# A change to a kernel

A Trainium2 kernel in Tile for eight cores. Each change is traced through the code before it is run; then its result is given, and at the end why.

## The inputs

From the reference program:

~~~python
kernel_name = 'mk_early_fusion_d1_tok_img1024_r4_a6e3a4'
~~~

The reference program's inputs, by name, type and shape, before any split over the cores:

~~~text
x: bfloat16 [32, 3, 96, 96]
txt: bfloat16 [32, 77, 256]
L0_tok_W: bfloat16 [256, 768]
L0_tok_b: bfloat16 [256]
L0_tok_cls_token: bfloat16 [1, 1, 256]
L0_tok_pos_enc: bfloat16 [1, 37, 256]
L0_attn_Wq: bfloat16 [256, 1024]
L0_attn_Wk: bfloat16 [256, 1024]
L0_attn_Wv: bfloat16 [256, 1024]
L0_attn_Wo: bfloat16 [1024, 256]
L0_ffn_router_w: bfloat16 [256, 8]
L0_ffn_router_b: bfloat16 [8]
L0_ffn_w1: bfloat16 [8, 256, 1024]
L0_ffn_b1: bfloat16 [8, 1024]
L0_ffn_w2: bfloat16 [8, 1024, 256]
L0_ffn_b2: bfloat16 [8, 256]
~~~

## The kernel

This version passes the check below.

~~~python
from concourse import mybir
import concourse.bass as bass
from concourse.libnrt import get_dma_mask_from_physical, logical_to_physical_core_id
A = mybir.ActivationFunctionType
ALU = mybir.AluOpType
AX = mybir.AxisListType
BF = mybir.dt.bfloat16
F16 = mybir.dt.float16
F32 = mybir.dt.float32
I32 = mybir.dt.int32
S = 114
NB = 4
D = 256
NE = 8
CAP = 570
SL = 128
SHIFT = 64
NEG = -1e30
def input_shard_spec():
    return {}
def kernel(tc, ins, outs):
    nc = tc.nc
    out = outs[0]
    PS = bass.MemoryType.PSUM
    groups = [list(range(8))]
    with tc.tile_pool(name="wt", bufs=1) as wp, tc.tile_pool(name="work", bufs=2) as kp:
        pools = [None]
        early = tc.tile_pool(name="early", bufs=1)
        fp = early.__enter__()
        def psum(shape, dt, tag):
            return pools[0].tile(shape, dt, tag=tag, name=tag, bufs={"mm": 2, "sc": 2, "ao": 2, "p1": 4, "po": 2}[tag])
        front = tc.tile_pool(name="psa", bufs=2, space=PS)
        pools[0] = front.__enter__()
        wtok = fp.tile([128, 2, 768], BF, name="wtok")
        nc.scalar.dma_start(out=wtok[:], in_=ins["L0_tok_W"].rearrange("(k p) f -> p k f", p=128))
        pid = nc.sync.partition_id()
        X = ins["x"].rearrange("b ch (nh p) w -> ch b p nh w", p=16)
        xs = fp.tile([48, NB, 6, 96], BF, name="xs")
        def load_x(eng, reg, j):
            for ch in range(3):
                eng.dma_start(
                    out=xs[ch * 16 : ch * 16 + 16, j],
                    in_=X[ch, bass.ds(reg + 8 * j, 1)].rearrange("o p n w -> (o p) n w"),
                )
        base = fp.tile([S, NB, D], BF, name="base")
        gpid = nc.gpsimd.partition_id()
        T = ins["txt"].rearrange("(j c) t d -> c t j d", c=8)
        pos = ins["L0_tok_pos_enc"].rearrange("o t d -> (o t) d")
        nc.scalar.dma_start(out=base[0:37], in_=pos.unsqueeze(1).to_broadcast([37, NB, D]))
        cb = wp.tile([2, D], BF, name="cb")
        wqk = wp.tile([128, 2, 2, 1024], BF, name="wqk")
        wv = wp.tile([128, 2, 1024], BF, name="wv")
        wo = wp.tile([128, 8, D], BF, name="wo")
        load_x(nc.sync, pid, 0)
        load_x(nc.sync, pid, 1)
        nc.sync.dma_start(out=wqk[:, 0], in_=ins["L0_attn_Wq"].rearrange("(k p) f -> p k f", p=128))
        load_x(nc.sync, pid, 2)
        nc.sync.dma_start(out=wqk[:, 1], in_=ins["L0_attn_Wk"].rearrange("(k p) f -> p k f", p=128))
        load_x(nc.sync, pid, 3)
        nc.sync.dma_start(out=wv[:], in_=ins["L0_attn_Wv"].rearrange("(k p) f -> p k f", p=128))
        nc.sync.dma_start(out=wo[:], in_=ins["L0_attn_Wo"].rearrange("(k p) f -> p k f", p=128))
        rwb = wp.tile([128, 2, NE], BF, name="rwb")
        nc.sync.dma_start(out=rwb[:], in_=ins["L0_ffn_router_w"].rearrange("(k p) e -> p k e", p=128))
        rbb = wp.tile([128, NE], BF, name="rbb")
        nc.sync.dma_start(out=rbb[:], in_=ins["L0_ffn_router_b"][:].unsqueeze(0).to_broadcast([128, NE]))
        b1r = wp.tile([64, 128], BF, name="b1r")
        nc.sync.dma_start(out=b1r[:], in_=ins["L0_ffn_b1"].rearrange("e (h p) -> (e h) p", p=128))
        b2r = wp.tile([128, D], BF, name="b2r")
        w1 = wp.tile([128, NE, 2, 1024], BF, name="w1")
        w2 = wp.tile([128, NE, 8, D], BF, name="w2")
        for e in range(NE):
            nc.sync.dma_start(out=w1[:, e], in_=ins["L0_ffn_w1"][e].rearrange("(k p) h -> p k h", p=128))
            nc.sync.dma_start(out=w2[:, e], in_=ins["L0_ffn_w2"][e].rearrange("(h p) d -> p h d", p=128))
        nc.scalar.preload_act_table_set("natural_log_exp_and_others")
        warm = wp.tile([128, 512], BF, name="warm")
        nc.vector.memset(warm[:], 0.0)
        idb = wp.tile([128, 128], BF, name="idb")
        xp = fp.tile([112, NB, 8, 37], BF, name="xp")
        WT = fp.tile([112, 8, D], BF, name="WT")
        idh = wp.tile([128, 128], F16, name="idh")
        idf = wp.tile([128, 128], F32, name="idf")
        ind = wp.tile([2, S], BF, name="ind")
        epst = wp.tile([128, 1], F32, name="epst")
        twot = wp.tile([128, 1], F32, name="twot")
        U = wp.tile([S, S], BF, name="U")
        ones = wp.tile([128, 128], BF, name="ones")
        xnT = wp.tile([128, 2, NB, 128], F16, name="xnT")
        oT = wp.tile([128, 8, NB, 128], F16, name="oT")
        qk = [wp.tile([128, 2, 2, 128], F16, name=f"qk{i}") for i in range(3)]
        pr = [wp.tile([S, 2, 2, 128], F16, name=f"pr{i}") for i in range(4)]
        v = wp.tile([S, NB, 16, 65], F16, name="v")
        gvT = wp.tile([128, NB, 128], F16, name="gvT")
        nc.vector.memset(WT[32:64], 0.0)
        nc.vector.memset(xp[32:64], 0.0)
        nc.vector.memset(xp[0:48, :, :, 0:1], 0.0)
        nc.vector.memset(xp[64:112, :, :, 0:1], 0.0)
        nc.vector.memset(epst[:], 1e-5)
        nc.vector.memset(twot[:], 2.0)
        with tc.manual_schedule(engines={mybir.EngineType.Pool}):
            nc.gpsimd.memset(b2r[:], 0.0)
            nc.gpsimd.memset(idb[:], 1.0)
            nc.gpsimd.affine_select(out=idb[:], in_=idb[:], pattern=[[-1, 128]], compare_op=ALU.is_equal, fill=0.0, base=0, channel_multiplier=1)
            nc.gpsimd.dma_start(out=base[37:S], in_=T[bass.ds(gpid, 1)].rearrange("o t j d -> (o t) j d"))
            nc.gpsimd.dma_start(out=cb[0:1], in_=ins["L0_tok_cls_token"].rearrange("a b d -> (a b) d"))
            nc.gpsimd.dma_start(out=cb[1:2], in_=ins["L0_tok_b"][:].unsqueeze(0))
            nc.gpsimd.memset(ind[:], 1.0)
            nc.gpsimd.affine_select(out=ind[:], in_=ind[:], pattern=[[-1, S]], compare_op=ALU.is_ge, fill=0.0, base=0, channel_multiplier=36)
            nc.gpsimd.affine_select(out=ind[:], in_=ind[:], pattern=[[1, S]], compare_op=ALU.is_ge, fill=0.0, base=0, channel_multiplier=-1)
            nc.gpsimd.memset(xnT[:, :, :, S:128], 0.0)
            for t in qk + pr:
                nc.gpsimd.memset(t[:, :, :, S:128], 0.0)
            nc.gpsimd.memset(v[:, :, :, 64:65], 1.0)
        nc.vector.tensor_copy(idh[:], idb[:])
        nc.vector.tensor_copy(idf[:], idb[:])
        for i in range(2):
            pwm = psum([128, 512], F32, "sc")
            for q in range(4):
                nc.tensor.matmul(pwm[:], lhsT=warm[:, 0:128], rhs=warm[:], start=True, stop=True)
        nc.sync.dma_start(out=b2r[0:NE], in_=ins["L0_ffn_b2"][:])
        for half in range(2):
            for q in range(4):
                pw = psum([48, 2, D], BF, "mm" if q % 2 else "sc")
                for i in range(2):
                    p2 = half * 8 + q * 2 + i
                    for db in range(2):
                        nc.tensor.transpose(
                            pw[:, i, db * 128 : db * 128 + 128],
                            wtok[:, db].rearrange("p (c e) -> p e c", e=16)[:, p2],
                            idb[:],
                        )
                [nc.vector.tensor_copy, nc.scalar.copy][q % 2](WT[half * SHIFT : half * SHIFT + 48, q * 2 : q * 2 + 2], pw[:])
        r1 = wp.tile([S, NB, D], F32, name="r1")
        mvs = wp.tile([S, 2, NB, 2], F32, name="mvs")
        rss = wp.tile([S, 2, NB], F32, name="rss")
        def ln_stats(src, which, b):
            st = kp.tile([S, 6], F32, name="st", bufs=4)
            nc.vector.bn_stats(st[:], src)
            mv, rs = mvs[:, which, b], rss[:, which, b : b + 1]
            nc.vector.bn_aggr(mv, st[:])
            nc.scalar.activation(rs, mv[:, 1:2], A.Ln, bias=epst[0:S])
            nc.scalar.activation(rs, rs, A.Exp, scale=-0.5)
            return mv, rs
        for b in range(NB):
            for half in range(2):
                cp = nc.vector.tensor_copy(
                    xp[half * SHIFT : half * SHIFT + 48, b, :, 1:37].rearrange("p e (h w) -> p h w e", h=6),
                    xs[:, b].rearrange("p h (w e) -> p h w e", e=16)[:, :, :, half * 8 : half * 8 + 8],
                )
                tc.keep_in_program_order(cp)
        for b in range(NB):
            ph = psum([S, D], F32, "sc")
            nc.tensor.matmul(ph[:], lhsT=idb[0:S, 0:S], rhs=base[:, b], start=True, stop=False)
            for q in range(8):
                nc.tensor.matmul(ph[0:37], lhsT=xp[:, b, q], rhs=WT[:, q], start=False, stop=False)
            nc.tensor.matmul(ph[:], lhsT=ind[:], rhs=cb[:], start=False, stop=True)
            mv, rs = ln_stats(ph[:], 0, b)
            xn = kp.tile([S, D], F16, name="xn")
            nc.vector.tensor_scalar(out=xn[:], in0=ph[:], scalar1=mv[:, 0:1], scalar2=rs, op0=ALU.subtract, op1=ALU.mult)
            rp = kp.tile([S, 1], F32, name="rp")
            nc.vector.tensor_scalar(out=rp[:], in0=rs, scalar1=1.0, scalar2=None, op0=ALU.add)
            nm = kp.tile([S, 1], F32, name="nm")
            nc.vector.scalar_tensor_tensor(out=nm[:], in0=mv[:, 0:1], scalar=-1.0, in1=rs, op0=ALU.mult, op1=ALU.mult)
            pt = psum([128, 2, S], F16, "ao")
            for k in range(2):
                nc.tensor.transpose(pt[:, k], xn[:, k * 128 : k * 128 + 128], idh[0:S, 0:S])
            nc.vector.tensor_copy(xnT[:, :, b, 0:S], pt[:])
            nc.scalar.activation(r1[:, b], ph[:], A.Identity, bias=nm[:], scale=rp[:])
        early.__exit__(None, None, None)
        late = tc.tile_pool(name="late", bufs=1)
        bp = late.__enter__()
        iot = wp.tile([S, SL, 4], F16, name="iot")
        idx = wp.tile([128, 128], F32, name="idx")
        pv8 = wp.tile([128, 8], F32, name="pv8")
        pv = wp.tile([128, 1], F32, name="pv")
        indt = wp.tile([S, NB, 32], BF, name="indt")
        wsel = wp.tile([32, NB, 128], BF, name="wsel")
        prow = wp.tile([32, NB], F32, name="prow")
        rbf = wp.tile([128, NE], F32, name="rbf")
        rwf = wp.tile([128, 2, NE], F32, name="rwf")
        cm = wp.tile([128, NE], F32, name="cm")
        b1T = wp.tile([128, 64], F32, name="b1T")
        idg = bp.tile([S, NE, NB, S + 1], F16, name="idg")
        PT = bp.tile([128, NE, NB, 128], F16, name="PT")
        def late_constants():
            nc.gpsimd.memset(ones[:], 1.0)
            nc.gpsimd.memset(U[:], 1.0)
            nc.gpsimd.affine_select(out=U[:], in_=U[:], pattern=[[1, S]], compare_op=ALU.is_ge, fill=0.0, base=0, channel_multiplier=-1)
            nc.gpsimd.memset(oT[:, :, :, S:128], 0.0)
            nc.gpsimd.memset(gvT[:], 0.0)
            nc.gpsimd.iota(iot[:], pattern=[[1, SL], [0, 4]], base=1, channel_multiplier=0, allow_small_or_imprecise_dtypes=True)
            nc.gpsimd.iota(pv8[:], pattern=[[1, 8]], base=0, channel_multiplier=0, allow_small_or_imprecise_dtypes=True)
            nc.gpsimd.tensor_copy(pv[:], pv8[:, bass.ds(gpid, 1)])
            nc.gpsimd.iota(idx[:].rearrange("p (b q) -> p b q", b=NB), pattern=[[-8, NB], [1, 32]], base=0, channel_multiplier=0, allow_small_or_imprecise_dtypes=True)
            nc.gpsimd.tensor_scalar(out=indt[:].rearrange("p b q -> p (b q)"), in0=idx[0:S], scalar1=pv[0:S], scalar2=None, op0=ALU.is_equal)
            nc.gpsimd.iota(prow[:], pattern=[[-8, NB]], base=0, channel_multiplier=1, allow_small_or_imprecise_dtypes=True)
            nc.gpsimd.tensor_scalar(out=prow[:], in0=prow[:], scalar1=pv[0:32], scalar2=None, op0=ALU.is_lt)
            nc.gpsimd.tensor_copy(wsel[:], prow[:].unsqueeze(2).to_broadcast([32, NB, 128]))
            nc.gpsimd.tensor_copy(rbf[:], rbb[:])
            pcm = psum([128, NE], F32, "ao")
            for k in range(2):
                nc.tensor.matmul(pcm[:], lhsT=ones[:], rhs=rwb[:, k], start=(k == 0), stop=(k == 1))
            nc.scalar.mul(cm[:], pcm[:], -1.0 / 256)
            for k in range(2):
                nc.gpsimd.tensor_tensor(out=rwf[:, k], in0=rwb[:, k], in1=cm[:], op=ALU.add)
            pb = psum([128, 64], BF, "ao")
            nc.tensor.transpose(pb[:], b1r[:], idb[0:64, 0:64])
            nc.scalar.copy(b1T[:], pb[:])
            nc.gpsimd.memset(PT[:, :, :, S:128], 0.0)
        h1 = wp.tile([S, NB, D], F32, name="h1")
        z16 = wp.tile([S, NB, D], F16, name="z16")
        lg = wp.tile([S, NB, NE], F32, name="lg")
        m01 = wp.tile([S, NB, NE], BF, name="m01")
        gate = wp.tile([S, NB, NE], F32, name="gate")
        rcs = wp.tile([S, 16, 4], F32, name="rcs")
        def v_proj(half, n):
            for b in (2 * half, 2 * half + 1):
                pv_ = psum([128, 8, 64], F32, "mm")
                for k in range(2):
                    nc.tensor.matmul(pv_[:], lhsT=xnT[:, k, b], rhs=wv[:, k, n * 512 : n * 512 + 512], start=(k == 0), stop=(k == 1))
                if b % 2:
                    nc.scalar.copy(v[:, b, n * 8 : n * 8 + 8, 0:64], pv_[0:S])
                else:
                    nc.vector.tensor_copy(v[:, b, n * 8 : n * 8 + 8, 0:64], pv_[0:S])
        def head_pair(half, hp):
            it = half * 8 + hp
            b0 = 2 * half
            pq = psum([128, 2, 2, S], F32, "mm")
            for t in range(2):
                for k in range(2):
                    nc.tensor.matmul(pq[:, t], lhsT=wqk[:, t, k, hp * 128 : hp * 128 + 128], rhs=xnT[:, k, b0 : b0 + 2, 0:S], start=(k == 0), stop=(k == 1))
            t = qk[it % 3]
            if it % 2:
                nc.vector.tensor_copy(t[:, :, :, 0:S], pq[:])
            else:
                nc.scalar.copy(t[:, :, :, 0:S], pq[:])
            if hp in (0, 4):
                v_proj(half, hp // 4)
            sc = psum([128, 2, 512], F32, "sc")
            for b in range(2):
                for h in range(2):
                    r = slice(h * 64, h * 64 + 64)
                    nc.tensor.matmul(sc[:, h, b * S : b * S + S], lhsT=t[r, 1, b], rhs=t[r, 0, b, 0:S], start=True, stop=True)
            p = pr[it % 4]
            nc.scalar.activation(p[:, :, :, 0:S], sc[0:S, :, 0 : 2 * S].rearrange("p h (b s) -> p h b s", b=2), A.Exp, scale=0.125, bias=twot[0:S])
            nc.gpsimd.affine_select(
                out=p[:, :, :, 0:S].rearrange("p h b s -> p (h b) s"),
                in_=p[:, :, :, 0:S].rearrange("p h b s -> p (h b) s"),
                pattern=[[0, 4], [1, S]], compare_op=ALU.is_ge, fill=0.0, base=0, channel_multiplier=-1,
            )
            weigh(half, hp, p, psum([128, 512], F32, "ao")[:])
        def weigh(half, hp, p, ao):
            two = lambda ap: ap.rearrange("p o b s -> p (o b) s")
            av = ao[:, 0:260].rearrange("p (h b d) -> p h b d", h=2, b=2)
            for h in range(2):
                for b in range(2):
                    nc.tensor.matmul(av[:, h, b], lhsT=p[:, h, b], rhs=v[:, bass.ds(half * 2 + b, 1), bass.ds(hp * 2 + h, 1)].rearrange("p q o d -> p (q o d)"), start=True, stop=True)
            rc = rcs[:, bass.ds(hp + half * 8, 1)].rearrange("p o g -> p (o g)")
            nc.vector.reciprocal(rc, av[0:S, :, :, 64].rearrange("p h b -> p (h b)"))
            o = kp.tile([S, 2, 2, 64], F16, name="o", bufs=4)
            nc.vector.tensor_tensor(
                out=o[:].rearrange("p b h d -> p h b d"),
                in0=av[0:S, :, :, 0:64],
                in1=rc.rearrange("p (h b) -> p h b", h=2).unsqueeze(3).to_broadcast([S, 2, 2, 64]),
                op=ALU.mult,
            )
            po = ao[:, 384:498].bitcast(F16).rearrange("p (b s) -> p b s", b=2)
            for b in range(2):
                nc.tensor.transpose(po[:, b], o[:, b].rearrange("p h d -> p (h d)"), idh[0:S, 0:S])
            nc.vector.tensor_copy(two(oT[:, bass.ds(hp, 1), bass.ds(half * 2, 2), 0:S]), po)
        def head_pair_true_max(half, hp):
            w = psum([128, 2, 512], F32, "sc")
            pq = w[:, 0, 0 : 4 * S].rearrange("p (t b s) -> p t b s", t=2, b=2)
            for t in range(2):
                for k in range(2):
                    nc.tensor.matmul(pq[:, t], lhsT=wqk[:, t, k, bass.ds(hp * 128, 128)], rhs=xnT[:, k, bass.ds(half * 2, 2), 0:S], start=(k == 0), stop=(k == 1))
            t = qk[0]
            nc.vector.tensor_copy(t[:, :, :, 0:S], pq)
            sc = w[:, 1, 0 : 4 * S].rearrange("p (h b s) -> p h b s", h=2, b=2)
            for b in range(2):
                for h in range(2):
                    r = slice(h * 64, h * 64 + 64)
                    nc.tensor.matmul(sc[:, h, b], lhsT=t[r, 0, b], rhs=t[r, 1, b, 0:S], start=True, stop=True)
            e = kp.tile([S, 4, S], F32, name="exact", bufs=1)
            nc.vector.tensor_copy(e[:], w[0:S, 1, 0 : 4 * S].rearrange("p (g s) -> p g s", g=4))
            nc.gpsimd.affine_select(out=e[:], in_=e[:], pattern=[[0, 4], [-1, S]], compare_op=ALU.is_ge, fill=NEG, base=0, channel_multiplier=1)
            mx = kp.tile([S, 4], F32, name="rowmax", bufs=1)
            nc.vector.tensor_reduce(out=mx[:], in_=e[:], axis=AX.X, op=ALU.max)
            nc.vector.tensor_tensor(out=e[:], in0=e[:], in1=mx[:].unsqueeze(2).to_broadcast([S, 4, S]), op=ALU.subtract)
            wt = kp.tile([S, 4, S], F16, name="weights", bufs=1)
            nc.scalar.activation(wt[:], e[:], A.Exp, scale=0.125)
            w2_ = psum([128, 2, 512], F32, "sc")
            pt = w2_[0:S, 0, 0 : 2 * S].bitcast(F16).rearrange("p (g s) -> p g s", g=4)
            for g in range(4):
                nc.tensor.transpose(pt[:, g], wt[:, g], idh[0:S, 0:S])
            p = pr[0]
            nc.vector.tensor_copy(p[:, :, :, 0:S].rearrange("p h b s -> p (h b) s"), pt)
            weigh(half, hp, p, w2_[:, 1])
        m8 = wp.tile([S, NB, 8], F32, name="m8")
        Pm = bp.tile([S, 2, NB, SL, 4], F16, name="Pm")
        slv = wp.tile([S, NB, NE], F16, name="slv")
        y16 = bp.tile([128, NE, D], F16, name="y16")
        xd = bp.tile([128, 2, NE, SL], F16, name="xd")
        def at(t, b):
            n = len(t.shape)
            letters = "o s e"[: 2 * n - 3]
            return t[:, bass.ds(b, 1)].rearrange("p " + letters + " -> p (" + letters[:3] + ")" + letters[3:])
        mvb = lambda b: at(mvs[:, 1], b)
        rsb = lambda b: rss[:, 1, bass.ds(b, 1)]
        def residual(b, pw):
            for hp in range(8):
                nc.tensor.matmul(pw, lhsT=at(oT[:, hp], b), rhs=wo[:, hp], start=(hp == 0), stop=(hp == 7))
            nc.vector.tensor_tensor(out=at(h1, b), in0=pw[0:S], in1=at(r1, b), op=ALU.add)
        def stats(b):
            st = kp.tile([S, 6], F32, name="st", bufs=4)
            nc.vector.bn_stats(st[:], at(h1, b))
            nc.vector.bn_aggr(mvb(b), st[:])
        def deviation(b):
            nc.scalar.activation(rsb(b), mvb(b)[:, 1:2], A.Ln, bias=epst[0:S])
            nc.scalar.activation(rsb(b), rsb(b), A.Exp, scale=-0.5)
        zt_ = lambda pz: pz[:, 0 : 2 * S].rearrange("p (k s) -> p k s", k=2)
        pl_ = lambda pz: pz[0:S, 256 : 256 + NE]
        ps_ = lambda pz: pz[0:S, 320 : 320 + NE]
        def transposed(b, pz, copy):
            zT = kp.tile([128, 2, S], F32, name="zT")
            src = at(h1, b)
            if not isinstance(b, int):
                fixed = kp.tile([S, D], F32, name="fixed", bufs=1)
                nc.vector.tensor_copy(fixed[:], src)
                src = fixed[:]
            for k in range(2):
                nc.tensor.transpose(zt_(pz)[:, k], src[:, k * 128 : k * 128 + 128], idf[0:S, 0:S])
            copy(zT[:], zt_(pz))
            return zT
        def router(zT, pz):
            for k in range(2):
                nc.tensor.matmul(pl_(pz), lhsT=zT[:, k], rhs=rwf[:, k], start=(k == 0), stop=(k == 1), skip_group_check=True)
        def logits(b, pz):
            nc.vector.scalar_tensor_tensor(out=at(lg, b), in0=pl_(pz), scalar=rsb(b), in1=rbf[0:S], op0=ALU.mult, op1=ALU.add)
        def top(b):
            nc.vector.max(at(m8, b), at(lg, b))
        def chosen(b):
            nc.vector.tensor_scalar(out=at(m01, b), in0=at(lg, b), scalar1=at(m8, b)[:, 1:2], scalar2=None, op0=ALU.is_ge)
        def earlier(src, bs, pz):
            for i in bs:
                nc.tensor.matmul(ps_(pz), lhsT=ones[0:S, 0:S], rhs=src[:, i], start=(i == 0), stop=False, skip_group_check=True)
        def count(b, pz, first=False):
            nc.tensor.matmul(ps_(pz), lhsT=U[:], rhs=at(m01, b), start=first, stop=True, skip_group_check=True)
        def slot(b, pz):
            nc.vector.tensor_tensor(out=at(slv, b), in0=ps_(pz), in1=at(m01, b), op=ALU.mult)
        def onehot(b, g):
            nc.vector.tensor_tensor(out=at(Pm[:, g], b), in0=iot[:], in1=at(slv, b)[:, g * 4 : g * 4 + 4].unsqueeze(1).to_broadcast([S, SL, 4]), op=ALU.is_equal)
        def normalise(b):
            nc.gpsimd.tensor_scalar(out=at(z16, b), in0=at(h1, b), scalar1=mvb(b)[:, 0:1], scalar2=rsb(b), op0=ALU.subtract, op1=ALU.mult)
        def post(b, prior):
            pw = psum([128, 2, 512], F32, "sc")
            pz = pw[:, 1]
            residual(b, pw[:, 0, 0:D])
            stats(b)
            deviation(b)
            router(transposed(b, pz, nc.vector.tensor_copy), pz)
            logits(b, pz)
            top(b)
            chosen(b)
            prior(pz)
            slot(b, pz)
            for g in range(2):
                onehot(b, g)
            normalise(b)
        def dispatch(pd, g, b):
            for k in range(2):
                nc.tensor.matmul(pd[k][:], lhsT=z16[:, b, k * 128 : k * 128 + 128], rhs=Pm[:, g, b], start=(b == 0), stop=(b == 3))
            if b == 3:
                nc.vector.tensor_copy(xd[:, 0, g * 4 : g * 4 + 4], pd[0][:].rearrange("p (s e) -> p e s", e=4))
                nc.scalar.copy(xd[:, 1, g * 4 : g * 4 + 4], pd[1][:].rearrange("p (s e) -> p e s", e=4))
        hTs = [bp.tile([128, 8, SL], F16, name=f"hT{i}") for i in range(3)]
        def up(e, banks=None):
            hT = hTs[e % 3]
            for q in range(2):
                p1 = psum([128, 4, SL], F32, "p1") if banks is None else banks[:, q].rearrange("p (i s) -> p i s", i=4)
                for i in range(4):
                    hb = q * 4 + i
                    for k in range(2):
                        nc.tensor.matmul(p1[:, i], lhsT=w1[:, e, k, hb * 128 : hb * 128 + 128], rhs=xd[:, k, e], start=(k == 0), stop=(k == 1))
                for i in range(4):
                    hb = q * 4 + i
                    nc.scalar.activation(hT[:, hb], p1[:, i], A.Gelu, bias=b1T[:, e * 8 + hb : e * 8 + hb + 1])
        okay = wp.tile([S, 64], F32, name="okay")
        good = wp.tile([S, 1], BF, name="good")
        safe = wp.tile([1, 1], I32, name="safe")
        gwarm = wp.tile([1, 1], F32, name="gwarm")
        m01c = wp.tile([S, NB, NE], BF, name="m01c")
        def gates_shifted():
            nc.vector.tensor_tensor(out=gate[:], in0=lg[:], in1=m8[:, :, 0:1].to_broadcast([S, NB, NE]), op=ALU.subtract)
        def gates():
            nc.scalar.activation(gate[:], gate[:], A.Exp)
            nc.scalar.activation(gwarm[:], gate[0:1, 0, 0:1], A.Gelu)
        for hp in range(8):
            head_pair(0, hp)
            tc.keep_in_program_order(
                nc.gpsimd.tensor_copy(idg[:, hp, :, 0:S], idh[0:S, 0:S].unsqueeze(1).to_broadcast([S, NB, S]))
            )
            if hp == 3:
                late_constants()
        for hp in range(8):
            head_pair(1, hp)
            if hp in (1, 4):
                b = hp // 4
                def prior(pz):
                    earlier(m01, range(b), pz)
                    count(b, pz, b == 0)
                post(b, prior)
        pd0 = [psum([128, 512], F32, "mm") for k in range(2)]
        for b in range(2):
            dispatch(pd0, 0, b)
        ws = [psum([128, 2, 512], F32, "sc") for i in range(2)]
        pzs = [w[:, 1] for w in ws]
        both = ((2, pzs[0]), (3, pzs[1]))
        for i in range(2):
            residual(2 + i, ws[i][:, 0, 0:D])
        sums = rcs[:].rearrange("p i g -> p (i g)")
        nc.vector.tensor_scalar(out=okay[:], in0=sums, scalar1=100.0, scalar2=None, op0=ALU.is_le)
        nc.vector.scalar_tensor_tensor(out=okay[:], in0=sums, scalar=1.0 / 60000, in1=okay[:], op0=ALU.is_ge, op1=ALU.mult)
        nc.vector.tensor_reduce(out=good[:], in_=okay[:], axis=AX.X, op=ALU.min)
        pf = psum([1, 1], F32, "ao")
        pd1 = [psum([128, 512], F32, "ao") for k in range(2)]
        ET = mybir.EngineType
        with tc.manual_schedule(engines={ET.PE, ET.DVE, ET.Activation}):
            def idle(n):
                for i in range(n):
                    nc.tensor.matmul(pd1[0][:], lhsT=warm[:, 0:128], rhs=warm[:], start=True, stop=True)
            nc.tensor.matmul(pf[:], lhsT=good[:], rhs=ones[0:S, 0:1], start=True, stop=True)
            stats(2)
            nc.vector.tensor_copy(safe[:], pf[:])
            stats(3)
            idle(1)
            zTs = [transposed(b, pz, nc.scalar.copy) for b, pz in both]
            for b, pz in both:
                deviation(b)
            idle(1)
            for zT, pz in zip(zTs, pzs):
                router(zT, pz)
            for b, pz in both:
                earlier(m01, range(2), pz)
            for b in range(2):
                dispatch(pd1, 1, b)
            for b, pz in both:
                logits(b, pz)
            for b, pz in both:
                top(b)
            for b, pz in both:
                chosen(b)
            nms = []
            for b, pz in both:
                nm = kp.tile([S, 1], F32, name="nm")
                nc.vector.scalar_tensor_tensor(out=nm[:], in0=mvb(b)[:, 0:1], scalar=-1.0, in1=rsb(b), op0=ALU.mult, op1=ALU.mult)
                nc.scalar.activation(z16[:, b], h1[:, b], A.Identity, bias=nm[:], scale=rsb(b))
            count(2, pzs[0])
            earlier(m01, (2,), pzs[1])
            count(3, pzs[1])
            gates_shifted()
            gates()
            for b, pz in both:
                slot(b, pz)
            for g in range(2):
                for b in (2, 3):
                    onehot(b, g)
            for g in range(2):
                for b in (2, 3):
                    dispatch([pd0, pd1][g], g, b)
            up(0, psum([128, 2, 512], F32, "sc"))
        safe_rows = nc.values_load(safe[0:1, 0:1], min_val=0, max_val=S)
        with tc.If(safe_rows < S, preferred_fallthrough_block=False):
            with tc.For_i(0, 2) as half:
                with tc.For_i(0, 8) as hp:
                    head_pair_true_max(half, hp)
            nc.vector.memset(m01c[:], 0.0)
            with tc.For_i(0, NB) as b:
                def prior(pz):
                    earlier(m01c, range(NB), pz)
                    count(b, pz)
                    nc.vector.tensor_copy(at(m01c, b), at(m01, b))
                post(b, prior)
            gates_shifted()
            gates()
            for b in range(NB):
                dispatch(pd0, 0, b)
                dispatch(pd1, 1, b)
            up(0, psum([128, 2, 512], F32, "sc"))
        front.__exit__(None, None, None)
        back = tc.tile_pool(name="psb", bufs=2, space=PS)
        pools[0] = back.__enter__()
        pc = psum([32, NE], F32, "mm")
        for b in range(NB):
            nc.tensor.matmul(pc[:], lhsT=indt[:, b], rhs=m01[:, b], start=(b == 0), stop=(b == 3))
        mine = wp.tile([32, NE], BF, name="mine")
        nc.vector.tensor_copy(mine[:], pc[:])
        every = wp.tile([32, 8, NE], BF, name="every")
        with tc.collective(replica_groups=groups, shared_outs=[every[:]], sems=1) as cc:
            (recv,) = cc.sems
            cc.remote_dma_broadcast_einops(every[:], mine[:], remote_sem=recv, repeat="R p f -> S p R f")
            cc.wait_inc(recv, 16, acquire=[every[:]])
        gk = wp.tile([S, NB, NE], F16, name="gk")
        sv = wp.tile([S, NB, NE], F16, name="sv")
        def local_counts():
            sm = wp.tile([S, NB], F32, name="sm")
            nc.vector.tensor_reduce(out=sm[:], in_=gate[:], axis=AX.X, op=ALU.add)
            nc.vector.reciprocal(sm[:], sm[:])
            nc.vector.tensor_tensor(out=gate[:], in0=gate[:], in1=sm[:].unsqueeze(2).to_broadcast([S, NB, NE]), op=ALU.mult)
            pi = psum([S, NB, NE], F32, "mm")
            nc.tensor.matmul(pi[:], lhsT=U[:], rhs=m01[:], start=True, stop=True)
            incl = wp.tile([S, NB, NE], F32, name="incl")
            nm1 = wp.tile([S, NB, NE], F32, name="nm1")
            nc.vector.tensor_scalar(out=nm1[:], in0=m01[:], scalar1=-8192.0, scalar2=8192.0, op0=ALU.mult, op1=ALU.add)
            nc.vector.tensor_tensor(out=incl[:], in0=nm1[:], in1=pi[:], op=ALU.add)
            return incl
        flag = wp.tile([1, 1], I32, name="flag")
        def capacity(incl):
            ev = wp.tile([32, NE], BF, name="ev")
            with nc.allow_low_precision("counts up to 114 are exact in bf16"):
                nc.vector.tensor_reduce(out=ev[:], in_=every[:].rearrange("p r e -> p e r"), axis=AX.X, op=ALU.add)
            poff = psum([128, NB, NE], F32, "mm")
            for b in range(NB):
                nc.tensor.matmul(poff[:, b], lhsT=wsel[:, b], rhs=ev[:], start=True, stop=True)
            pos_ = wp.tile([S, NB, NE], F32, name="pos_")
            nc.vector.tensor_tensor(out=pos_[:], in0=incl[:], in1=poff[0:S], op=ALU.add)
            nc.vector.scalar_tensor_tensor(out=gk[:], in0=pos_[:], scalar=CAP + 0.5, in1=gate[:], op0=ALU.is_le, op1=ALU.mult)
            nc.gpsimd.tensor_copy(idg[:, :, :, S : S + 1].rearrange("p e b o -> p b (e o)"), gk[:])
            nc.vector.scalar_tensor_tensor(out=sv[:], in0=pos_[:], scalar=CAP + 0.5, in1=slv[:], op0=ALU.is_le, op1=ALU.mult)
            mx = wp.tile([S, 1], F32, name="mx")
            nc.vector.tensor_reduce(out=mx[:], in_=sv[:].rearrange("p b e -> p (b e)"), axis=AX.X, op=ALU.max)
            over = wp.tile([S, 1], BF, name="over")
            nc.vector.tensor_scalar(out=over[:], in0=mx[:], scalar1=SL + 0.5, scalar2=None, op0=ALU.is_ge)
            return over
        def overflow(over):
            pf = psum([1, 1], F32, "po")
            nc.tensor.matmul(pf[:], lhsT=over[:], rhs=ones[0:S, 0:1], start=True, stop=True)
            nc.vector.tensor_copy(flag[:], pf[:])
        def gated_b2():
            pgt = psum([NE, NB, S], F16, "po")
            for b in range(NB):
                nc.tensor.transpose(pgt[:, b], gk[:, b], idh[0:S, 0:S])
            nc.vector.tensor_copy(gvT[0:NE, :, 0:S], pgt[:])
        def down(e):
            hT = hTs[e % 3]
            pt = psum([128, NB, S + 1], F32, "mm")
            p2 = psum([128, D], F32, "po")
            def transposed_onehots():
                for b in range(NB):
                    nc.tensor.matmul(pt[:, b], lhsT=Pm[:, e // 4, b, :, e % 4], rhs=idg[:, e, b], start=True, stop=True)
            if e > 0:
                transposed_onehots()
            for hb in range(8):
                nc.tensor.matmul(p2[:], lhsT=hT[:, hb], rhs=w2[:, e, hb], start=(hb == 0), stop=(hb == 7))
            if e == 0:
                transposed_onehots()
            gs = kp.tile([128, 1], F32, name="gs")
            nc.vector.tensor_reduce(out=gs[:], in_=pt[:, :, S], axis=AX.X, op=ALU.add)
            nc.vector.tensor_scalar(out=y16[:, e], in0=p2[:], scalar1=gs[:], scalar2=None, op0=ALU.mult)
            nc.vector.tensor_copy(PT[:, e, :, 0:S], pt[:, :, 0:S])
        def one_expert(e):
            one = lambda ap: ap.rearrange("p o f -> p (o f)")
            Pe = kp.tile([S, NB, SL], F16, name="Pe", bufs=1)
            nc.vector.tensor_tensor(
                out=Pe[:],
                in0=iot[:, :, 0].unsqueeze(1).to_broadcast([S, NB, SL]),
                in1=sv[:, :, bass.ds(e, 1)].to_broadcast([S, NB, SL]),
                op=ALU.is_equal,
            )
            pd = psum([128, 2, SL], F32, "mm")
            xe = kp.tile([128, 2, SL], F16, name="xe", bufs=1)
            for k in range(2):
                for b in range(NB):
                    nc.tensor.matmul(pd[:, k], lhsT=z16[:, b, k * 128 : k * 128 + 128], rhs=Pe[:, b], start=(b == 0), stop=(b == 3))
            nc.vector.tensor_copy(xe[:], pd[:])
            hT = kp.tile([128, 8, SL], F16, name="hTo", bufs=1)
            for q in range(2):
                p1 = psum([128, 4, SL], F32, "mm")
                for i in range(4):
                    hb = q * 4 + i
                    for k in range(2):
                        nc.tensor.matmul(p1[:, i], lhsT=one(w1[:, bass.ds(e, 1), k, hb * 128 : hb * 128 + 128]), rhs=xe[:, k], start=(k == 0), stop=(k == 1))
                up_ = kp.tile([128, 4, SL], F32, name="upo", bufs=1)
                nc.vector.tensor_copy(up_[:], p1[:])
                for i in range(4):
                    hb = q * 4 + i
                    nc.scalar.activation(hT[:, hb], up_[:, i], A.Gelu, bias=b1T[:, bass.ds(e * 8 + hb, 1)])
            pt = psum([128, NB, S + 1], F32, "mm")
            for b in range(NB):
                nc.tensor.matmul(pt[:, b], lhsT=Pe[:, b], rhs=one(idg[:, bass.ds(e, 1), b]), start=True, stop=True)
            gs = kp.tile([128, 1], F32, name="gso", bufs=1)
            nc.vector.tensor_reduce(out=gs[:], in_=pt[:, :, S], axis=AX.X, op=ALU.add)
            PTe = kp.tile([128, NB, S], F16, name="PTe", bufs=1)
            nc.vector.tensor_copy(PTe[:], pt[:, :, 0:S])
            p2 = psum([128, D], F32, "po")
            for hb in range(8):
                nc.tensor.matmul(p2[:], lhsT=hT[:, hb], rhs=one(w2[:, bass.ds(e, 1), hb]), start=(hb == 0), stop=(hb == 7))
            ye = kp.tile([128, D], F16, name="ye", bufs=1)
            nc.vector.tensor_scalar(out=ye[:], in0=p2[:], scalar1=gs[:], scalar2=None, op0=ALU.mult)
            for b in range(NB):
                pe = psum([S, D], F32, "po")
                nc.tensor.matmul(pe[:], lhsT=PTe[:, b], rhs=ye[:], start=True, stop=True)
                nc.vector.tensor_tensor(out=h1[:, b], in0=h1[:, b], in1=pe[:], op=ALU.add)
        res = bp.tile([128, NB, D], BF, name="res")
        nc.gpsimd.memset(res[96:128], 0.0)
        allr = [wp.tile([128, 8, D], BF, name=f"allr{b}") for b in range(NB)]
        gather = tc.collective(replica_groups=groups, shared_outs=[t[:] for t in allr], sems=NB)
        cc = gather.__enter__()
        in_order = lambda: tc.manual_schedule(engines={mybir.EngineType.PE})
        with in_order():
            incl = local_counts()
            up(1)
            up(2)
            over = capacity(incl)
            down(0)
            overflow(over)
            up(3)
        more = nc.values_load(flag[0:1, 0:1], min_val=0, max_val=S)
        with tc.If(more > 0, preferred_fallthrough_block=False):
            with tc.For_i(0, 3):
                nc.vector.tensor_scalar(out=sv[:], in0=sv[:], scalar1=-float(SL), scalar2=None, op0=ALU.add)
                with tc.For_i(0, NE) as e:
                    one_expert(e)
        with in_order():
            for e in range(1, NE):
                down(e)
                if e + 3 < NE:
                    up(e + 3)
                if e == 3:
                    gated_b2()
            for b in range(NB):
                po = psum([128, D], F32, "p1")
                nc.tensor.matmul(po[:], lhsT=gvT[:, b], rhs=b2r[:], start=True, stop=False)
                for e in range(NE):
                    nc.tensor.matmul(po[:], lhsT=PT[:, e, b], rhs=y16[:, e], start=False, stop=(e == 7))
                nc.vector.tensor_tensor(out=res[0:S, b], in0=po[0:S], in1=h1[:, b], op=ALU.add)
        for arm in tc.SwitchCoreId([mybir.EngineType.Pool, mybir.EngineType.SP], n=512):
            rank = arm.logical % 8
            phys = lambda r: logical_to_physical_core_id(arm.logical - rank + r, arm.node_id_4, trn_type="TRN2")
            to = phys(0)
            masks = [get_dma_mask_from_physical(phys(r), to) for r in range(8)]
            for b in range(NB):
                cc.remote_dma(
                    allr[b][:, rank],
                    res[:, b],
                    remote_sem=cc.sems[b],
                    pid=to % 8,
                    routing_id=arm.pa.rid,
                    dma_engine_mask=masks[rank],
                )
            if rank == 0:
                own = lambda b: nc.sync.dma_start(out=out[8 * b], in_=res[0:S, b])
                own(0)
                own(1)
                for b in range(NB):
                    cc.wait_inc(cc.sems[b], sum(bin(m).count("1") for m in masks), acquire=[allr[b][:]])
                    nc.sync.dma_start(out=out[8 * b + 1 : 8 * b + 8].rearrange("r t d -> t r d"), in_=allr[b][0:S, 1:8])
                    if b + 2 < NB:
                        own(b + 2)
        gather.__exit__(None, None, None)
        back.__exit__(None, None, None)
        late.__exit__(None, None, None)
~~~

## The check

Each version is built for the chip and then run in the instruction-level simulator with its race detector on. The run must end, and the outputs must be finite and agree with the reference within bounds. A version can fail by a data race, a semaphore race, a deadlock, NaN or inf, wrong values, a read of memory that it has not written, or a refusal by the build. The simulator fills memory that was never written with NaN and refuses most reads of bytes that still belong to an earlier tile. Tile gives a tile its slot at its first write; tiles of one tag take their slots in the order in which the code first writes them, while other ready work may be reordered; a deadlock over slots is found when the kernel is built.

## Change 1, to the kernel above

~~~diff
--- before.py
+++ after.py
@@ -376,7 +376,7 @@
         def up(e, banks=None):
             hT = hTs[e % 3]
             for q in range(2):
-                p1 = psum([128, 4, SL], F32, "p1") if banks is None else banks[:, q].rearrange("p (i s) -> p i s", i=4)
+                p1 = psum([128, 4, SL], F32, "p1") if banks is None else banks[q][:].rearrange("p (i s) -> p i s", i=4)
                 for i in range(4):
                     hb = q * 4 + i
                     for k in range(2):
@@ -467,7 +467,7 @@
             for g in range(2):
                 for b in (2, 3):
                     dispatch([pd0, pd1][g], g, b)
-            up(0, psum([128, 2, 512], F32, "sc"))
+            up(0, [psum([128, 512], F32, "mm") for q in range(2)])
         safe_rows = nc.values_load(safe[0:1, 0:1], min_val=0, max_val=S)
         with tc.If(safe_rows < S, preferred_fallthrough_block=False):
             with tc.For_i(0, 2) as half:
@@ -482,14 +482,16 @@
                 post(b, prior)
             gates_shifted()
             gates()
+            again = [psum([128, 512], F32, "mm") for k in range(2)]
             for b in range(NB):
-                dispatch(pd0, 0, b)
+                dispatch(again, 0, b)
                 dispatch(pd1, 1, b)
-            up(0, psum([128, 2, 512], F32, "sc"))
+            up(0, [psum([128, 512], F32, "mm") for q in range(2)])
         front.__exit__(None, None, None)
         back = tc.tile_pool(name="psb", bufs=2, space=PS)
         pools[0] = back.__enter__()
         pc = psum([32, NE], F32, "mm")
+        print("DBG", [(x, getattr(pc, x, None)) for x in dir(pc) if not x.startswith("__")][:60])
         for b in range(NB):
             nc.tensor.matmul(pc[:], lhsT=indt[:, b], rhs=m01[:, b], start=(b == 0), stop=(b == 3))
         mine = wp.tile([32, NE], BF, name="mine")
@@ -547,11 +549,11 @@
             def transposed_onehots():
                 for b in range(NB):
                     nc.tensor.matmul(pt[:, b], lhsT=Pm[:, e // 4, b, :, e % 4], rhs=idg[:, e, b], start=True, stop=True)
-            if e > 0:
+            if e > 1:
                 transposed_onehots()
             for hb in range(8):
                 nc.tensor.matmul(p2[:], lhsT=hT[:, hb], rhs=w2[:, e, hb], start=(hb == 0), stop=(hb == 7))
-            if e == 0:
+            if e <= 1:
                 transposed_onehots()
             gs = kp.tile([128, 1], F32, name="gs")
             nc.vector.tensor_reduce(out=gs[:], in_=pt[:, :, S], axis=AX.X, op=ALU.add)
~~~

### Trace

1. Inventory of the diff.
- `up`: with `banks` given, `p1` becomes `banks[q][:].rearrange(...)`, so `banks` is a list of tiles instead of one two-bank tile.
- Call before `safe_rows`: two `[128, 512]` F32 tiles of tag "mm" replace one "sc" tile.
- Repair branch: `again` (two "mm" tiles) replaces `pd0`, and `up(0, ...)` there also takes two "mm" tiles.
- After `pc = psum([32, NE], F32, "mm")`: a `print` over `dir(pc)`.
- `down`: the one-hot matmuls of e = 1 move from before to after the eight `hT`/`w2` matmuls. Tags "mm" (`pt`) and "po" (`p2`).

2. Shapes in `up`. `banks[q]` is [128, 512] F32, which is 2048 bytes per partition, one bank. `rearrange("p (i s) -> p i s", i=4)` gives [128, 4, 128]. q runs 0 and 1, and the list has two entries. `up(1)`, `up(2)`, `up(3)` and later pass no banks, so they use "p1", which `back` has. Every matmul writes `p1[:, i]`, 128 columns inside one bank. For i = 0, k = 0 starts and k = 1 stops, then i = 1 starts. The start of i = 1 clears bits over the bank but keeps data, and group i = 0 is already finished. Sums stay right.

3. PSUM space in `front`: "mm" 2 × 1 bank, "sc" 2 × 2 banks, "ao" 2 × 1 bank, total 8. The new tiles are one bank each under "mm" with bufs 2, so no tag grows.

4. Can the first `up(0)` get its "mm" slots? `pd0` holds both. Its writers are `dispatch(pd0, 0, b)` for b = 0, 1, then `dispatch([pd0, pd1][g], g, b)` with g = 0, b = 2, 3. At b = 3 the readers are `nc.vector.tensor_copy(xd[:, 0, 0:4], ...)` and `nc.scalar.copy(xd[:, 1, 0:4], ...)`. A later use of `pd0` would hold the slots beyond `up(0)` and form a cycle. The old branch had one, `dispatch(pd0, 0, b)`, and the diff turns exactly that into `dispatch(again, 0, b)`. No other printed line names `pd0` after this. Its release depends only on those two copies.

5. The order under `manual_schedule` for PE, DVE and Activation. PE: dispatch g0 b2, g0 b3, g1 b2, g1 b3, then `up(0)` q = 0. DVE: one-hots for g0 and g1, then the `xd` copies. ACT: `gates()`, `xd` copies, then Gelu. The PE's q = 0 matmul waits for the DVE copy of `pd0[0]`. That copy waits for PE's g0 b3, which is earlier on PE. The q = 1 matmul waits for the ACT copy of `pd0[1]`, which comes before all Gelus on ACT. ACT's Gelu of q = 0 waits only for q = 0 matmuls. Every wait points backward in program order, so no cycle.

6. Is there a stale bank problem between `pd0` and the new tiles? The PE write to the bank must follow the DVE or ACT read. Slot reuse goes through the release of the old tile, which depends on all accessors. The wait on the copy also closes the bank × quadrant collision that the Trainium skill's PSUM page describes. `up(0)` reads `xd[:, k, 0]` for k = 0 and 1, written by the same two copies.

7. `pd1` stays alive into the branch on "ao", as before. Does anything in the branch ask for "ao"? `weigh(half, hp, p, w2_[:, 1])` takes its bank from "sc", and `post` uses "sc". Nothing there requests "ao".

8. "mm" inside the branch. At entry the two slots belonged to `up(0)`'s tiles, whose last readers are the eight Gelus before the branch. Nothing after names them. `head_pair_true_max` and `post` take "sc" only, so `again` is first written at `dispatch(again, 0, 0)`. For b = 0 both `again[0]` and `again[1]` get start=True; b = 1 and 2 accumulate; b = 3 stops and copies. `dispatch(pd1, 1, b)` interleaves in other banks. Tiles three and four of the branch, for `up(0)`, wait for the two `xd` copies at b = 3, which precede them. Two live "mm" tiles at any time against bufs = 2. The count closes.

9. Does the branch still recompute everything `pd0` held? `again` starts afresh at b = 0 and covers b = 0..3 with `Pm[:, 0, b]`, so nothing depends on earlier contents. `z16` and `Pm` are rewritten by `post` for all b.

10. `ws` and "sc". Formerly `up(0)` took the slot after `ws[0]`. Now no "sc" tile follows `ws` before the branch; in the branch the first is `w`. The last readers of `ws` are the `slot` ops and the earlier `residual` adds, all before. No missing wait arises from the removed tile, since no code used it as an order.

11. Crossing to `back`. After `front.__exit__`, `pc` and later tiles occupy banks formerly held by front tags. All front tiles now have their last access at or before the branch's end; `pc` comes after. Back totals "mm" 2, "p1" 4, "po" 2: 8 banks. The banks given to "p1" and "po" may now belong to different old tiles, but a PSUM pool on the bytes of a released pool waits by default for all of that pool's users.

12. The `print`. It runs while the kernel is traced and adds no instruction. `getattr(pc, x, None)` swallows only AttributeError; a property that asserts, for instance on an address not yet assigned, would abort the build. The class of `pc` is not printed, so this cannot be decided. Bound methods are not called and merely print.

13. `down(1)`. Condition `e > 1` is false and `e <= 1` is true, so the one-hots are issued once, after `p2`. `down(0)`: `e > 1` false, `e <= 1` true, as before. `down(4)`: first condition only. Each e issues them exactly once.

14. Does the moved block create a slot cycle? For e = 1, `p2` ("po") is written first and `pt` ("mm") second. `p2` needs a "po" slot: earlier holders are `down(0)`'s `p2`, read by the `y16` op, and `pf`, read by the `flag` copy. `pt` needs "mm": earlier holders are `poff` and `down(0)`'s `pt`. All those readers are DVE ops of earlier code and wait on nothing from e = 1. The DVE order for e = 1, `gs` then `y16` then `PT`, waits on PE work that is already issued. `down(2)` writes `pt` first and needs the slot of `down(0)`'s `pt`, whose last reader is its `PT` copy.

15. Operands of the moved matmuls: `Pm[:, 0, b, :, 1]` and `idg[:, 1, b]`, whose column S comes from the `gk` copy in `capacity`, earlier in code. `pt` is 4 × 115 × 4 = 1840 bytes, inside one bank.

16. Weighing. The riskiest new access is PE writing the "mm" banks of `pd0` in `up(0)`. It is closed by the two `xd` copies at b = 3 together with the switch to `again`, which ends `pd0`'s life there. The reordering in `down` preserves values. The residual risk is an attribute of `pc` that raises during the `print`, which would show as a build failure. The forecast is a pass.

Verdict before the run: it passes the check (chance of passing: 84 in 100).

### Result

The version passed the check.

## Why change 1 passed

A near version deadlocked:

~~~text
concourse.bass_interp.DeadlockException: Deadlock detected!
Tile mm_1038 (needed by I-1040, InstMatmult from kernel.py::383) is waiting for a slot of tag 'mm' (without tag= or offset=, a tile's tag is its name) of pool 'psa' (bufs=2); all of that tag's slots are held by mm_934, mm_935.
If the tiles on a line above must be live at the same time, raise bufs= for their tag or give some of them another tag.
Core 0, ins I-1041, InstMatmult from kernel.py::383 deadlocked waiting for instruction I-1040, InstMatmult from kernel.py::383 to start in instruction I-1041
[cut]
~~~

From that version to this one:

~~~diff
--- before.py
+++ after.py
@@ -483,6 +483,7 @@
             gates_shifted()
             gates()
+            again = [psum([128, 512], F32, "mm") for k in range(2)]
             for b in range(NB):
-                dispatch(pd0, 0, b)
+                dispatch(again, 0, b)
                 dispatch(pd1, 1, b)
             up(0, [psum([128, 512], F32, "mm") for q in range(2)])
@@ -491,4 +492,5 @@
         pools[0] = back.__enter__()
         pc = psum([32, NE], F32, "mm")
+        print("DBG", [(x, getattr(pc, x, None)) for x in dir(pc) if not x.startswith("__")][:60])
         for b in range(NB):
             nc.tensor.matmul(pc[:], lhsT=indt[:, b], rhs=m01[:, b], start=(b == 0), stop=(b == 3))
~~~

The place most easily broken is slot ownership of tag "mm" in pool 'psa', which has two slots. `pd0` holds both. The first `up(0, [psum([128, 512], F32, "mm") for q in range(2)])` needs both, so every access to `pd0` has to lie before it. The last ones are the two `xd` copies that `dispatch` issues at b == 3. In the repair branch, `again = [psum([128, 512], F32, "mm") for k in range(2)]` with `dispatch(again, 0, b)` keeps it so: nothing later names `pd0`.

The near version kept `dispatch(pd0, 0, b)` there, after `up(0)`. Its message says tile mm_1038 is waiting for a slot of tag 'mm' while all slots are held by mm_934 and mm_935. By the diff's hunk header, kernel.py::383 is the matmul in `up`. The holders are a consecutively numbered pair of tag 'mm', which fits the two `pd0` tiles, whose use the repair changes. A tile gives up its slot only after all its accessors, and some of `pd0`'s stood in the repair branch, which rewrites the `xd` that the waiting `up(0)` reads and so had to come after it, so the wait closed on itself. The slot count comes from the code and the message; the release rule is Tile's.

Inside the branch `again` takes the slots after the Gelus of the first `up(0)`, and the second `up(0)` takes them after the b == 3 copies. The added `print` emits no instruction.

On a chip. No chip run of this version is shown, and a pass in the simulator leaves that open.

The trace in hindsight. The forecast was right. Step 4 decided it: it said a later use of `pd0` would hold the slots beyond `up(0)` and form a cycle, which the near version's message bears out, and it named `dispatch(again, 0, b)` as the cure. One slip there: "The old branch had one" is true of the use, but the passing kernel had no cycle, since its `up(0)` took tag "sc".

Step 5 is wrong that the ACT copy of `pd0[1]` comes before all Gelus on ACT: `gates()` issues one into `gwarm` earlier. The copy does precede every Gelu of `up(0)`, so the conclusion stands.

Step 14 lists the earlier holders of "mm" and "po" for `down(1)` and `down(2)` without the tiles of `one_expert`, which takes both tags in the branch between `down(0)` and `down(1)`. Their readers are DVE operations inside that branch, so they wait on nothing from e = 1 and no cycle follows.

Step 10 holds: the old `up(0)` took one two-bank "sc" tile after `ws`. Recounted: front 2 + 4 + 2 = 8 banks, back 2 + 4 + 2 = 8, `pt` 4 × 115 × 4 = 1840 bytes.

Step 12 left open whether `getattr` raises; the result settles that it does not.

To carry over. When a tile moves to a tag whose slots are all held, look for every later use of the holders, branches included; each one that has to come after the new tile's first write keeps a slot, and if no other slot of the tag can come free, the build deadlocks.
